# Conditioned token mixing followed by a top-two mixture-of-experts feed-forward layer

A Trainium2 kernel in raw Bass, and a series of changes to it. Each change is traced through the code, then its result is given.

TensorE mixes each tile of x with condition weights fetched by index, while a router picks two of eight experts per token and VectorE turns their ranks into slot lists. The mixed rows and the softmax gates go to xf_dram and gates_dram, and src_row and dst_row name, for each of the forty slot tiles, the row to fetch and the row of out to update. For each expert gpsimd issues gathers for five tiles of rows, TensorE runs the gated feed-forward on weights split into high and low parts, and ScalarE, or VectorE for the last expert, scales the result by the gate. The first seven experts are scatter-added into out, which starts as a copy of x; the last expert's prior rows are gathered, summed on VectorE and stored. Each engine has its own instruction stream, and explicit semaphores order them against each other and against the DMAs.

## The inputs

The reference program's inputs, by name, type and shape:

~~~text
x: float32 [32, 64, 512]
itok_B_1_198: int32 [32]
L0_cond_weights: float32 [200, 64, 64]
L0_ffn_Wr: float32 [8, 512]
L0_ffn_Wg: float32 [8, 352, 512]
L0_ffn_Wu: float32 [8, 352, 512]
L0_ffn_Wd: float32 [8, 512, 352]
~~~

## The kernel

This version passes the check below. Parts that the changes do not touch are left out, as marked.

~~~python
from contextlib import ExitStack
import concourse.bass as bass
from concourse import mybir
B, C, D, H = 32, 64, 64, 512
N = B * D
S = 200
E, I = 8, 352
TOP = 2
CAP = int(1.25 * (N * TOP / E))
P = 128
TT = N // P
KH = H // P
KI = (I + P - 1) // P
IP = KI * P
IR = I - (KI - 1) * P
TPE = CAP // P
NT = E * TPE
A = TOP * TT
Q = 32
PLACED = B // 2
CQ = P // PLACED
CP = C // CQ
FAR = 100000
UNIT = [(k * 2 * I, (k + 1) * 2 * I) for k in range(KH)] + [(KH * 2 * I, KH * 2 * I + KI * H)]
NU = len(UNIT)
DOWN = UNIT[-1][0]
WC = UNIT[-1][1]
XR = 4
NM = TT // 2
HALF = TT // 2
AQ = 8
BEFORE_RANKS = 4
W0_EARLY = 1
LG = ((0, 3), (3, 5), (5, 7), (7, NM))
GATED = 2 * LG[1][1]
EARLY_PAIRS = 2
WARM_UP = 10
KEEP_WARM = 18
BASE = TPE - 1
WIDE = BASE * P
PART = I - 2 * P
MIX = P - PART
REST = PART - MIX
SQ = 32
CROSSED = 2
# ... lines 46 to 49 left out
I32 = mybir.dt.int32
U32 = mybir.dt.uint32
U16 = mybir.dt.uint16
ALU = mybir.AluOpType
ACT = mybir.ActivationFunctionType
AX = mybir.AxisListType.X
def build(nc, x, cond, wcond, wr, wgu, wd, out):
    xf_dram = nc.dram_tensor("xf_dram", (N + 1, H), F32, kind="Internal").ap()
    gates_dram = nc.dram_tensor("gates_dram", (N + 1, E), F32, kind="Internal").ap()
    ctx = ExitStack()
    with ctx:
        def sb(name, shape, dt=F32):
            return ctx.enter_context(nc.sbuf_tensor(name, shape, dt))
        def pb(name):
            return ctx.enter_context(nc.psum_tensor(name, [P, 512], F32))
        def pb2(name):
            return ctx.enter_context(nc.psum_tensor(name, [P, 2, 512], F32))
        def sem(name):
            return ctx.enter_context(nc.semaphore(name))
# ... lines 69 to 73 left out
        iota_q = sb("iota_q", [P, P, AQ], F16)
        iota_t = sb("iota_t", [P, NT, A], F16)
        number = sb("number", [P, NT, A], F16)
        spare = sb("spare", [P, NT])
        carry = sb("carry", [P, E, A + 1])
        condb = sb("condb", [P, HALF + 1], I32)
        row_i = sb("row_i", [P, 1], I32)
        part_i = sb("part_i", [P, 2], I32)
        part = sb("part", [P, 2])
        cidx = sb("cidx", [P, HALF + 1], U32)
        wq = sb("wq", [P, TT, D])
        wr_sb = sb("wr_sb", [P, KH, Q])
        turned_sb = sb("turned_sb", [P, XR, KH, P])
        xrT = sb("xrT", [P, 2, 2 * P])
        xr = sb("xr", [P, TT, E])
# ... lines 89 to 91 left out
        v8 = sb("v8", [P, TT, 8])
        i8 = sb("i8", [P, TT, 8], U32)
        ohp = sb("ohp", [P, E, A + 1], BF16)
        oh = ohp[:, :, 1:A + 1]
# ... lines 96 to 102 left out
        slot = sb("slot", [P, A], I32)
        slot_i = sb("slot_i", [P, 2, A], I32)
        slot_tp = sb("slot_tp", [P, 2, A], F16)
        pick_t = sb("pick_t", [P, NT, A], F16)
        odd = sb("odd", [P, NT], U32)
        token = sb("token", [P, NT], U32)
        empty = sb("empty", [P, NT])
        src_row = sb("src_row", [P, NT], U32)
        dst_row = sb("dst_row", [P, NT], U32)
        src_turn = sb("src_turn", [P, E - CROSSED, BASE], U32)
        raw = sb("raw", [P, WC])
        w = sb("w", [P, 2, 2, WC], F32R)
        xhi = sb("xhi", [P, 3, H], F32R)
        xlo = sb("xlo", [P, 3, H], F32R)
        g_sb = sb("g_sb", [P, WIDE])
        h_sb = sb("h_sb", [P, IP])
        hhi = sb("hhi", [P, 3, IP], F32R)
        hlo = sb("hlo", [P, 3, IP], F32R)
        gate = sb("gate", [P, TT, E])
        gate_g = sb("gate_g", [P, TPE, E])
        pick_p = (turned_sb[:, :, :, :].rearrange("p r k c -> p (r k c)").bitcast(F16)
                  .rearrange("p (g q a) -> p g q a", q=P, a=AQ))
        with nc.sbuf_tensor("x_sb", [P, TT, H], F32) as x_sb,                 nc.sbuf_tensor("xf_sb", [P, TT, H], F32) as xf_sb:
            pass
        xhi4 = sb("xhi4", [P, KH, WIDE], F32R)
        xlo4 = sb("xlo4", [P, KH, WIDE], F32R)
        hhi4 = sb("hhi4", [P, KI, WIDE], F32R)
        hlo4 = sb("hlo4", [P, KI, WIDE], F32R)
        h4 = sb("h4", [P, WIDE])
        h4_last = sb("h4_last", [P, WIDE])
        w_rest = sb("w_rest", [P, 2, KH, 2, REST], F32R)
        xg = sb("xg", [P, TPE, H])
        y_sb = sb("y_sb", [P, TPE, H])
        squares = sb("squares", [P, H // SQ, BASE, SQ])
        tile_row = slot_i[:, :, :].rearrange("p c a -> p (c a)")[:, 0:NT].bitcast(U32)
        wsel_sb = xf_sb[:, :, :].rearrange("p j h -> p (j h)")[:, TT * H - CP * D:TT * H]
        low_banks = [pb(f"bank{n}") for n in range(4)]
        ps_lg = pb2("bank4_5")
        ps_last = pb2("bank6_7")
        bank = low_banks + [ps_lg[:, 0, :], ps_lg[:, 1, :], ps_last[:, 0, :], ps_last[:, 1, :]]
        ps_tT = ps_xf = bank[0:XR]
        ps_xrT, ps_xr = bank[6:8]
        ps_total = bank[6][:, 0:E * (A + 1)]
        ps_slot = bank[6][:, 512 - NT:512]
        ps_rank = bank[7][:, 0:E * A]
        ps_hT, ps_xT, ps_y = bank[7], bank[2], bank[0:2]
        consts = sem("consts")
        CONSTS = 17
        IDENT = 3
        RANKS = 12
        pad_ok = sem("pad_ok")
        warm_clear = sem("warm_clear")
        cond_in = sem("cond_in")
        wr_in = sem("wr_in")
        x_in = [sem(f"x_in{m}") for m in range(NM)]
        part_ok = sem("part_ok")
# ... lines 159 to 187 left out
        lists_ok = sem("lists_ok")
        out_init = sem("out_init")
        raw_in = [sem(f"raw_in{u}") for u in range(NU)]
        whi_ok = sem("whi_ok")
# ... lines 192 to 202 left out
        silu_ok = sem("silu_ok")
        h_ok = sem("h_ok")
        hT_ps = sem("hT_ps")
        hhi_ok = sem("hhi_ok")
        hlo_ok = sem("hlo_ok")
        y_ps = sem("y_ps")
        rest_clear = sem("rest_clear")
        rest_copy = sem("rest_copy")
        rest_ok = sem("rest_ok")
        acc_ps = sem("acc_ps")
        silu4_ok = sem("silu4_ok")
        prod_ok = sem("prod_ok")
        hhi4_ok = sem("hhi4_ok")
        hlo4_ok = sem("hlo4_ok")
        down_ps = sem("down_ps")
        y_ok = sem("y_ok")
        prior_in = [sem(f"prior_in{t}") for t in range(TPE)]
        y_last_ok = sem("y_last_ok")
        y_out = [sem(f"y_out{t}") for t in range(TPE)]
        block = ctx.enter_context(nc.Block())
        x_t = x.rearrange("(j p) h -> p j h", p=P)
        xf_t = xf_dram[0:N, :].rearrange("(p j) h -> p j h", j=TT)
        TURN_DVE = [1, 2, 5, 6, 9]
        TURN_ACT = [j for j in range(TT) if j not in TURN_DVE]
        def group_of(j):
            return [g for g, (a, b) in enumerate(LG) if a * 2 <= j < b * 2][0]
        def lg_view(a, b):
            banks, first = (ps_lg, 0) if b <= LG[2][1] * 2 else (ps_last, LG[3][0] * 2)
            return (banks[:, :, (a - first) // 2 * E:(b - first) // 2 * E]
                    .rearrange("p o (j e) -> p j o e", e=E))
        def lg_of(j):
            return lg_view(j // 2 * 2, j // 2 * 2 + 2)[:, 0, j % 2, :]
        def gate_up_banks(s):
            return bank[3:5] if s == 1 else bank[5:7]
        def x_buffer(s):
            return 2 if s == TPE - 1 else s % 2
        def prior_rows(t):
            if t < BASE:
                return turned_sb[:, t, :, :].rearrange("p k c -> p (k c)")
            return pick_t[:, :, :].rearrange("p t a -> p (t a)")[:, 0:2 * H].bitcast(F32)
        def passed_over(eng, e, full, short):
            more_there = eng.value_load(more[0:1, e:e + 1])
            with eng.If(more_there > 0):
                full()
            with eng.Else():
                short()
        def turn_bank(t):
            return bank[(2, 5, 6, 2)[t]]
        def y_bank(e, t):
            return bank[t % 2 if e == 0 else t % 3]
        def fifth_turns(e):
            return 2 * TPE + e - 1
        def turned_rows(e, t):
            rows = turn_bank(t)[:, :] if e < CROSSED else xg[:, t, :]
            return rows.rearrange("p (k c) -> p k c", k=KH)
        MIXED, REMAINDER, GATE_0, UP_0, GATE_1, UP_1 = range(6)
        ACC_BANK = (bank[3], bank[4], bank[5], bank[6], bank[3], bank[4])
        ACCS, SILUS, PRODS, HALVES, DOWNS = 7, 5, 4, 4, 6
        LEFT, RIGHT = slice(0, H // 2), slice(H // 2, H)
        @block.sync
        def _(sp):
            def load_x(m):
                js = slice(m * 2, m * 2 + 2)
                sp.dma_start(x_sb[:, js, :], x_t[:, js, :]).then_inc(x_in[m], 16)
            sp.dma_start(condb[:, :], cond[:, :]).then_inc(cond_in, 16)
            load_x(0)
            load_x(1)
            sp.dma_start(wr_sb[:, :, :], wr[:, :, :]).then_inc(wr_in, 16)
            for m in range(2, NM):
                load_x(m)
            sp.dma_start(xf_dram[N:N + 1, :], x[0:1, :]).then_inc(xf_out, 16)
            sp.dma_start(gates_dram[N:N + 1, :], x[0:1, 0:E]).then_inc(gates_out, 16)
            def place(j):
                sp.dma_start(wq[:, j, :], wsel_sb[(j - HALF) * 2 * CQ:(j - HALF + 1) * 2 * CQ, :]
                             .rearrange("q (c d) -> q c d", d=D)).then_inc(placed[group_of(j) - 1], 16)
            sp.wait_ge(wsel_in, 16)
            for j in range(HALF, TT):
                place(j)
            def load_unit(e, u):
                a, b = UNIT[u]
                if u < KH:
                    sp.dma_start(raw[:, a:b], wgu[bass.ds(e, 1), u * P:(u + 1) * P, :]
                                 .rearrange("o p i -> (o p) i")).then_inc(raw_in[u], 16)
                else:
                    full = (KI - 1) * P
                    sp.dma_start(raw[:, a:a + (KI - 1) * H].rearrange("p (c h) -> p c h", c=KI - 1),
                                 wd[bass.ds(e, 1), 0:full, :]
                                 .rearrange("o (c p) h -> p (o c) h", p=P)).then_inc(raw_in[u], 16)
                    sp.dma_start(raw[0:IR, a + (KI - 1) * H:b], wd[bass.ds(e, 1), full:I, :]
                                 .rearrange("o p h -> (o p) h")).then_inc(raw_in[u], 16)
            sp.wait_ge(pad_ok, 1)
            for u in range(KH):
                load_unit(0, u)
            for m in range(NM - 1):
                sp.wait_ge(xf_ok, m * 2 + 2)
                sp.dma_start(xf_t[:, m * 2:m * 2 + 2, :],
                             xf_sb[:, m * 2:m * 2 + 2, :]).then_inc(xf_out, 16)
            for j in range(TT - 2, TT):
                sp.wait_ge(xf_ok, j + 1)
                sp.dma_start(xf_t[:, j:j + 1, :], xf_sb[:, j:j + 1, :]).then_inc(xf_out, 16)
            sp.wait_ge(gates_ok, 2)
            sp.dma_start(gates_dram[0:N, :].rearrange("(p j) e -> p j e", j=TT),
                         gate[:, :, :]).then_inc(gates_out, 16)
            load_unit(0, KH)
            sp.wait_ge(xg_in[0], 16)
            for u in range(NU):
                sp.wait_ge(wlo0_ok, u + 1)
                load_unit(1, u)
            for t in range(TPE):
                sp.wait_ge(xg_in[t], 16)
            for q in range(TT // XR):
                rows = slice(q * XR * P, (q + 1) * XR * P)
                sp.dma_start(out[rows, :], x[rows, :]).then_inc(out_init, 16)
            sp.dma_start(out[N:N + CAP, :], x[0:CAP, :]).then_inc(out_init, 16)
            def cross(e):
                for a in range(BASE):
                    if a == 0:
                        sp.wait_ge(squares_ok, BASE * (e - CROSSED + 1))
                    sp.dma_start(xg[:, a, :],
                                 squares[a * SQ:(a + 1) * SQ, :, :, :]
                                 .rearrange("i (q k) t j -> i q (k t j)", q=P // SQ)
                                 ).then_inc(crossed_in[a], 16)
            for e in range(2, E):
                for u in range(NU):
                    if u == KH and e > CROSSED:
                        cross(e)
                    sp.wait_ge(wlo_ok, (e - 2) * NU + u + 1)
                    load_unit(e, u)
                    if u == 0 and e == CROSSED + 1:
                        cross(CROSSED)
            for t in range(TPE):
                sp.wait_ge(y_out[t], 16 * E)
        @block.gpsimd
        def _(pool):
            nc.gpsimd.iota(row_i[:, :], [[0, 1]], base=0,
                           channel_multiplier=1).then_inc(consts, 1)
            nc.gpsimd.memset(ident[:, :], 0.0).then_inc(consts, 1)
            pool.wait_ge(consts, 2)
            nc.gpsimd.affine_select(out=ident[:, :], in_=ident[:, :], compare_op=ALU.not_equal,
                                    fill=1.0, base=0, pattern=[[-1, P]],
                                    channel_multiplier=1).then_inc(consts, 1)
            pool.wait_ge(cidx_ok, 2)
            nc.gpsimd.indirect_dma_start(
                out=wsel_sb[:, :], out_offset=None,
                in_=wcond.rearrange("(r c) d -> r (c d)", c=CP),
                in_offset=bass.IndirectOffsetOnAxis(ap=cidx[:, HALF:HALF + 1], axis=0),
            ).then_inc(wsel_in, 16)
            for j in range(HALF):
                nc.gpsimd.indirect_dma_start(
                    out=wq[:, j, :], out_offset=None, in_=wcond[:, :],
                    in_offset=bass.IndirectOffsetOnAxis(ap=cidx[:, j:j + 1], axis=0),
                ).then_inc(row_in[group_of(j)], 16)
            nc.gpsimd.memset(ones[:, :], 1.0).then_inc(consts, 1)
            nc.gpsimd.memset(upper[:, :], 1.0).then_inc(consts, 1)
            pool.wait_ge(consts, IDENT + 2)
            nc.gpsimd.affine_select(out=upper[:, :], in_=upper[:, :], compare_op=ALU.is_ge,
                                    fill=0.0, base=0, pattern=[[1, P]],
                                    channel_multiplier=-1).then_inc(consts, 1)
            nc.gpsimd.iota(iota_e[:, :], [[1, E]], base=0, channel_multiplier=0,
                           allow_small_or_imprecise_dtypes=True).then_inc(consts, 1)
            nc.gpsimd.memset(carry[:, :, :], 1.0).then_inc(consts, 1)
            pool.wait_ge(consts, IDENT + 5)
            nc.gpsimd.tensor_copy(upper_odd[:, :], upper[:, :]).then_inc(consts, 1)
            nc.gpsimd.memset(carry[:, :, 0:1], 0.0).then_inc(consts, 1)
            pool.wait_ge(consts, IDENT + 7)
            nc.gpsimd.memset(upper_odd[0:C, C:P], 0.0).then_inc(consts, 1)
            pool.wait_ge(consts, RANKS - 1)
            nc.gpsimd.memset(upper_odd[C:P, 0:C], 1.0).then_inc(consts, 1)
            pool.wait_ge(consts, RANKS)
            for t, pattern, base, step in (
                    (iota_t[:, :, :], [[1, NT], [0, A]], 0, 0),
                    (number[:, :, :], [[0, NT], [0, TOP], [-1, TT]], N, -TT),
                    (iota_q[:, :, :], [[1, P], [0, AQ]], 0, 0),
                    (spare[:, :], [[0, E], [P, TPE]], N - N // TT, 1)):
                nc.gpsimd.iota(t, pattern, base=base, channel_multiplier=step,
                               allow_small_or_imprecise_dtypes=True).then_inc(consts, 1)
            nc.gpsimd.memset(h_sb[:, I:IP], 0.0).then_inc(consts, 1)
            pool.wait_ge(lists_ok, 1)
            pool.wait_ge(xf_out, 16 * (TT // 2 + 2))
            def filled(n):
                return dict(bounds_check=N - 1, oob_is_err=False) if n >= TPE else {}
            def gather(n):
                e, t = n // TPE, n % TPE
                if e > CROSSED and t == BASE:
                    pool.wait_ge(xT_ps, fifth_turns(e - 1))
                elif e > CROSSED:
                    pool.wait_ge(xlo_ok, n - TPE + 1)
                elif e > 0:
                    pool.wait_ge(xT_ps, n - TPE + 1)
                if e > 0 and t == BASE:
                    pool.wait_ge(xg_in[BASE], 16 * e)
                rows = src_row[:, n:n + 1]
                if e >= CROSSED and t < BASE:
                    rows = src_turn[:, e - CROSSED, t:t + 1]
                nc.gpsimd.indirect_dma_start(
                    out=xg[:, t, :], out_offset=None, in_=xf_dram[:, :],
                    in_offset=bass.IndirectOffsetOnAxis(ap=rows, axis=0), **filled(n),
                ).then_inc(xg_in[t], 16)
            def gather_gates(n):
                if n >= TPE:
                    pool.wait_ge(y_ok, n - TPE + 1)
                    if n % TPE == BASE:
                        pool.wait_ge(gate_in[BASE], 16 * (n // TPE))
                nc.gpsimd.indirect_dma_start(
                    out=gate_g[:, n % TPE, :], out_offset=None, in_=gates_dram[:, :],
                    in_offset=bass.IndirectOffsetOnAxis(ap=src_row[:, n:n + 1], axis=0),
                    **filled(n),
                ).then_inc(gate_in[n % TPE], 16)
            def scattered(experts):
                for q in range(TPE):
                    pool.wait_ge(y_out[q], 16 * experts)
            def gather_prior(t):
                n = NT - TPE + t
                nc.gpsimd.indirect_dma_start(
                    out=prior_rows(t), out_offset=None, in_=out[:, :],
                    in_offset=bass.IndirectOffsetOnAxis(ap=dst_row[:, n:n + 1], axis=0),
                ).then_inc(prior_in[t], 16)
            def store(t):
                n = NT - TPE + t
                pool.wait_ge(y_last_ok, t + 1)
                nc.gpsimd.indirect_dma_start(
                    out=out[:, :], in_=y_sb[:, t, :], in_offset=None,
                    out_offset=bass.IndirectOffsetOnAxis(ap=dst_row[:, n:n + 1], axis=0),
                    **filled(n),
                ).then_inc(y_out[t], 16)
            def scatter(n):
                if n % TPE == 0 and n > 0:
                    scattered(n // TPE)
                pool.wait_ge(y_ok, n + 1)
                nc.gpsimd.indirect_dma_start(
                    out=out[:, :], in_=y_sb[:, n % TPE, :], in_offset=None,
                    out_offset=bass.IndirectOffsetOnAxis(ap=dst_row[:, n:n + 1], axis=0),
                    compute_op=ALU.add,
                ).then_inc(y_out[n % TPE], 16)
            for n in range(TPE):
                gather(n)
            nc.gpsimd.memset(h4_last[PART:P, :], 0.0).then_inc(rest_clear, 1)
            pool.wait_ge(gates_out, 32)
            for n in range(TPE):
                gather_gates(n)
            pool.wait_ge(lists_ok, 2)
            for n in range(TPE, 2 * TPE):
                gather(n)
            pool.wait_ge(out_init, 16 * (TT // XR + 1))
            pool.wait_ge(lists_ok, 3)
            for n in range(2 * TPE, 3 * TPE - 1):
                gather(n)
            for n in range(TPE):
                scatter(n)
                gather_gates(n + TPE)
            for e in range(1, E - 1):
                for n in range((e + 2) * TPE - 1, min((e + 3) * TPE - 1, NT)):
                    gather(n)
                for n in range(e * TPE, (e + 1) * TPE):
                    scatter(n)
                    gather_gates(n + TPE)
            scattered(E - 1)
            for t in range(TPE):
                gather_prior(t)
            for t in range(TPE):
                store(t)
        @block.scalar
        def _(act):
            def xf_copy(n, s):
                act.wait_ge(xf_ps, n + 1)
                nc.scalar.activation(xf_sb[:, bass.ds(n, 1), 0:H], ps_xf[s][:, :].unsqueeze(1),
                                     ACT.Copy).then_inc(xf_ok, 1)
            for j in TURN_ACT:
                act.wait_ge(tT_ps, j + 1)
                if j >= XR:
                    act.wait_ge(xrT_ps, j // 2 - 1)
                nc.scalar.activation(turned_sb[:, j % XR, :, :],
                                     ps_tT[j % XR][:, :].rearrange("p (k c) -> p k c", k=KH),
                                     ACT.Copy).then_inc(tT_act_ok, 1)
            def w_high(u, half, e):
# ... lines 478 to 485 left out
            def exps(h):
                act.wait_ge(sub_ok, (1, 3)[h])
                js = (slice(0, GATED), slice(GATED, TT))[h]
                nc.scalar.activation(ex[:, js, :], lg[:, js, :], ACT.Exp).then_inc(ex_ok, 1)
            for n in range(2):
                xf_copy(n, n)
            exps(0)
            for n in range(2, XR):
                xf_copy(n, n)
            for u in range(W0_EARLY):
                w_high(u, 0, 0)
            for n in range(XR, XR + 2):
                xf_copy(n, n - XR)
            exps(1)
            for n in range(XR + 2, 2 * XR):
                xf_copy(n, n - XR)
            with act.Fori(2, TT // XR) as i:
                for s in range(XR):
                    xf_copy(i * XR + s, s)
            for u in range(W0_EARLY, KH):
                w_high(u, 0, 0)
            def x_high(s):
                act.wait_ge(xT_ps, s + 1)
                nc.scalar.activation(xhi[:, x_buffer(s), :], ps_xT[:, :],
                                     ACT.Copy).then_inc(xhi_ok, 1)
            def base_x_high(e, t, n):
                if e < CROSSED:
                    act.wait_ge(xT_ps, e * TPE + t + 1)
                else:
                    act.wait_ge(crossed_in[t], 16 * (e - CROSSED + 1))
                    act.wait_ge(acc_ps, ACCS * (e - 2) + UP_1 + 1)
                nc.scalar.activation(xhi4[:, :, t * P:(t + 1) * P], turned_rows(e, t),
                                     ACT.Copy).then_inc(xhi_ok, n)
            def fifth_x_high(e):
                act.wait_ge(xT_ps, fifth_turns(e))
                nc.scalar.activation(xhi[:, 2, :], ps_xT[:, :], ACT.Copy).then_inc(xhi_ok, 1)
            def y_scale(e, t, n, ps_ok, count):
                act.wait_ge(ps_ok, count)
                act.wait_ge(y_out[t], e * 16)
                act.wait_ge(gate_in[t], (e + 1) * 16)
                nc.scalar.activation(y_sb[:, t, :], y_bank(e, t)[:, :], ACT.Copy,
                                     scale=gate_g[:, t, e:e + 1]).then_inc(y_ok, n)
# ... lines 528 to 548 left out
            def h_high(c, n):
                source = h4_last if c == KI - 1 else h4
                nc.scalar.activation(hhi4[:, c, :], source[:, :], ACT.Copy).then_inc(hhi4_ok, n)
# ... lines 552 to 554 left out
                def next_w_high(u):
                    if e + 1 < E:
                        w_high(u, 1 - half, e + 1)
# ... lines 558 to 616 left out
            def with_fifth():
                first_expert(BASE - 1, 1)
                first_expert(BASE, 1)
# ... lines 620 to 623 left out
        def _(dve):
            nc.vector.memset(warm[:, :], 0.0).then_inc(warm_clear, 1)
            dve.wait_ge(consts, 1)
            nc.vector.tensor_scalar(part_i[:, 0:1], row_i[:, :], CQ - 1, None,
                                    ALU.bitwise_and).then_inc(part_ok, 1)
            nc.vector.tensor_scalar(part_i[:, 1:2], row_i[:, :], C - 1, None,
                                    ALU.bitwise_and).then_inc(part_ok, 1)
            dve.wait_ge(part_ok, 2)
            nc.vector.tensor_copy(part[:, :], part_i[:, :]).then_inc(part_ok, 1)
# ... lines 633 to 640 left out
            chain = [0]
            def link(ins):
                chain[0] += 1
                ins.then_inc(route, 1)
                dve.wait_ge(route, chain[0])
            def turn_copy(j):
                dve.wait_ge(tT_ps, j + 1)
                if j >= XR:
                    dve.wait_ge(xrT_ps, j // 2 - 1)
                nc.vector.tensor_copy(
                    turned_sb[:, j % XR, :, :],
                    ps_tT[j % XR][:, :].rearrange("p (k c) -> p k c", k=KH)).then_inc(tT_dve_ok, 1)
            def xrT_copy(m):
                dve.wait_ge(xrT_ps, m + 1)
                nc.vector.tensor_copy(xrT[:, m % 2, :], ps_xrT[:, 0:2 * P]).then_inc(xrT_ok, 1)
            def xr_sum(m):
                dve.wait_ge(xr_ps, m + 1)
                parts = ps_xr[:, 0:2 * P].rearrange("p (j k c) -> p j c k", j=2, k=KH)
                nc.vector.reduce_sum(xr[:, m * 2:m * 2 + 2, :], parts[:, :, 0:E, :],
                                     AX).then_inc(xr_ok, 1)
            def top_two(g):
                dve.wait_ge(lg_ps, g + 1)
                tiles_of = range(LG[g][0] * 2, LG[g][1] * 2)
                for j in tiles_of:
                    last = nc.vector.max(v8[:, j, :], lg_of(j))
                link(last)
                for j in tiles_of:
                    last = nc.vector.max_index(i8[:, j, :], v8[:, j, :], lg_of(j))
                last.then_inc(top_ok, 1)
                dve.wait_ge(top_ok, g + 1)
            top = i8[:, :, 0:TOP].rearrange("p j c -> p c j")
            def one_hot(h):
                js = slice(h * HALF, (h + 1) * HALF)
                wide = [P, E, TOP, HALF]
                nc.vector.tensor_tensor(
                    oh.rearrange("p e (c j) -> p e c j", c=TOP)[:, :, :, js],
                    iota_e[:, :].unsqueeze(2).unsqueeze(3).broadcast_to(wide),
                    top[:, :, js].unsqueeze(1).broadcast_to(wide),
                    ALU.is_equal).then_inc(oh_ok, 1)
# ... lines 680 to 689 left out
            def subtract(a, b):
                nc.vector.tensor_tensor(lg[:, a:b, :].rearrange("p (j o) e -> p j o e", o=2),
                                        lg_view(a, b),
                                        v8[:, a:b, 0:1].rearrange("p (j o) e -> p j o e", o=2)
                                        .broadcast_to([P, (b - a) // 2, 2, E]),
                                        ALU.subtract).then_inc(sub_ok, 1)
            def gates(h):
                a, b = ((0, GATED), (GATED, TT))[h]
                dve.wait_ge(ex_ok, h + 1)
                link(nc.vector.reduce_sum(sm[:, a:b], ex[:, a:b, :], AX))
                link(nc.vector.reciprocal(sm[:, a:b], sm[:, a:b]))
                nc.vector.tensor_tensor(gate[:, a:b, :], ex[:, a:b, :],
                                        sm[:, a:b].unsqueeze(2).broadcast_to([P, b - a, E]),
                                        ALU.mult).then_inc(gates_ok, 1)
# ... lines 704 to 720 left out
            def flat(t):
                return t[:, :, :].rearrange("p e a -> p (e a)")
            link(nc.vector.tensor_tensor_scan(flat(run), flat(carry),
                                              ps_total, 0.0,
                                              ALU.mult, ALU.add))
            link(nc.vector.tensor_tensor(rk[:, :, :], run[:, :, 0:A], within, ALU.add))
            link(nc.vector.tensor_tensor(rk[:, :, :], rk[:, :, :], oh, ALU.mult))
            link(nc.vector.reduce_sum(r1[:, :], rk[:, :, :].rearrange("p e a -> p a e"), AX))
            nc.vector.tensor_scalar(over[:, :], r1[:, :], float(CAP), float(FAR),
                                    ALU.is_gt, ALU.mult)
            link(nc.vector.scalar_tensor_tensor(
                slot_f[:, :].rearrange("p (c j) -> p c j", c=TOP), top, float(CAP),
                r1[:, :].rearrange("p (c j) -> p c j", c=TOP), ALU.mult, ALU.add))
            link(nc.vector.scalar_tensor_tensor(slot[:, :], over[:, :], -1.0, slot_f[:, :],
                                                ALU.add, ALU.add))
            nc.vector.tensor_scalar(slot_i[:, 0, :], slot[:, :], P.bit_length() - 1, None,
                                    ALU.arith_shift_right)
            link(nc.vector.tensor_scalar(slot_i[:, 1, :], slot[:, :], P - 1, None, ALU.bitwise_and))
            nc.vector.tensor_copy(slot_tp[:, :, :], slot_i[:, :, :]).then_inc(slot_ok, 1)
            dve.wait_ge(slot_ok, 1)
            wide = [P, NT, A]
            link(nc.vector.tensor_tensor(pick_t[:, :, :], iota_t[:, :, :],
                                         slot_tp[:, 0, :].unsqueeze(1).broadcast_to(wide),
                                         ALU.is_equal))
            nc.vector.tensor_tensor(pick_t[:, :, :], pick_t[:, :, :], number[:, :, :],
                                    ALU.mult).then_inc(what_ok, 1)
            for q in range(A // AQ):
                nc.vector.tensor_tensor(
                    pick_p[:, q, :, :], iota_q[:, :, :],
                    slot_tp[:, 1, q * AQ:(q + 1) * AQ].unsqueeze(1).broadcast_to([P, P, AQ]),
                    ALU.is_equal).then_inc(pick_ok, 1)
            nc.vector.tensor_scalar(more[:, :].unsqueeze(2), run[0:1, :, A:A + 1],
                                    -float((TPE - 1) * P), 0.0,
                                    ALU.add, ALU.max).then_inc(more_ok, 1)
            def w0_low(u):
                a, b = UNIT[u]
                dve.wait_ge(whi_ok, u + 1)
                nc.vector.tensor_tensor(w[:, 0, 1, a:b], raw[:, a:b], w[:, 0, 0, a:b].bitcast(F32),
                                        ALU.subtract).then_inc(wlo0_ok, 1)
            for u in range(W0_EARLY):
                w0_low(u)
            dve.wait_ge(slot_ps, 1)
            got = ps_slot
            nc.vector.tensor_scalar(src_row[:, :], got, -1.0, float(N), ALU.mult,
                                    ALU.add).then_inc(lists_ok, 1)
            nc.vector.scalar_tensor_tensor(empty[:, :], got, 0.0, spare[:, :], ALU.is_equal,
                                           ALU.mult)
            dve.wait_ge(lists_ok, 1)
            nc.vector.tensor_scalar(tile_row, src_row[:, :], TT - 1, P.bit_length() - 1,
                                    ALU.bitwise_and, ALU.logical_shift_left)
            nc.vector.tensor_scalar(odd[:, :], src_row[:, :], 1, C.bit_length() - 1,
                                    ALU.bitwise_and, ALU.logical_shift_left)
            link(nc.vector.tensor_scalar(token[:, :], src_row[:, :], TT.bit_length() - 1, None,
                                         ALU.logical_shift_right))
            link(nc.vector.tensor_tensor(token[:, :], token[:, :], odd[:, :], ALU.bitwise_xor))
            link(nc.vector.tensor_tensor(token[:, :], token[:, :], tile_row,
                                         ALU.bitwise_or))
            nc.vector.tensor_tensor(dst_row[:, :], token[:, :], empty[:, :],
                                    ALU.add).then_inc(lists_ok, 1)
            for u in range(W0_EARLY, KH):
                w0_low(u)
            by_tile = src_row[:, :].rearrange("p (e t) -> p e t", t=TPE)
            for a in range(BASE):
                for t in range(BASE):
                    last = nc.vector.tensor_copy(
                        src_turn[a * SQ:(a + 1) * SQ, :, t:t + 1],
                        by_tile[t * SQ:(t + 1) * SQ, CROSSED:E, a:a + 1])
            last.then_inc(lists_ok, 1)
            def x_low(s):
                b = x_buffer(s)
                dve.wait_ge(xhi_ok, s + 1)
                nc.vector.tensor_tensor(xlo[:, b, :], ps_xT[:, :], xhi[:, b, :].bitcast(F32),
                                        ALU.subtract).then_inc(xlo_ok, 1)
            def base_x_low(e, t, n):
                dve.wait_ge(xhi_ok, e * TPE + t + 1)
                cols = slice(t * P, (t + 1) * P)
                nc.vector.tensor_tensor(xlo4[:, :, cols], turned_rows(e, t),
                                        xhi4[:, :, cols].bitcast(F32),
                                        ALU.subtract).then_inc(xlo_ok, n)
            def fifth_x_low(e):
                dve.wait_ge(xhi_ok, e * TPE + TPE)
                nc.vector.tensor_tensor(xlo[:, 2, :], ps_xT[:, :], xhi[:, 2, :].bitcast(F32),
                                        ALU.subtract).then_inc(xlo_ok, 1)
# ... lines 804 to 815 left out
            def token_product(ps_up):
                nc.vector.tensor_tensor(h_sb[:, 0:2 * P], g_sb[:, PART:I], ps_up[:, 0:2 * P],
                                        ALU.mult)
                return nc.vector.tensor_tensor(h_sb[:, 2 * P:I], g_sb[:, 0:PART],
                                               ps_up[:, 2 * P:I], ALU.mult)
# ... lines 821 to 840 left out
                def next_w_low(u):
                    if e + 1 < E:
                        w_low(u, e + 1)
                def turn_squares(t):
                    if e + 1 < E:
                        dve.wait_ge(xg_in[t], 16 * (e + 2))
                        if e + 1 > CROSSED:
                            dve.wait_ge(crossed_in[t], 16 * (e - CROSSED + 1))
                        nc.vector.transpose(squares[:, :, t, :],
                                            xg[:, t, :].rearrange("p (i b) -> p b i", i=SQ)
                                            ).then_inc(squares_ok, 1)
                def h_low(c, n):
                    source = h4_last if c == KI - 1 else h4
                    nc.vector.tensor_tensor(hlo4[:, c, :], source[:, :],
                                            hhi4[:, c, :].bitcast(F32),
                                            ALU.subtract).then_inc(hlo4_ok, n)
                def last_y(t, n, count):
                    dve.wait_ge(down_ps, down + count)
                    dve.wait_ge(y_out[t], 16 * e)
                    dve.wait_ge(gate_in[t], 16 * (e + 1))
                    dve.wait_ge(prior_in[t], 16)
                    nc.vector.scalar_tensor_tensor(
                        y_sb[:, t, :], y_bank(e, t)[:, :], gate_g[:, t, e:e + 1],
                        prior_rows(t), ALU.mult, ALU.add).then_inc(y_last_ok, n)
# ... lines 865 to 939 left out
            def with_fifth():
                first_expert(BASE - 1, 1)
                first_expert(BASE, 1)
# ... lines 943 to 946 left out
        def _(pe):
            def turned(j):
                if j in TURN_ACT:
                    pe.wait_ge(tT_act_ok, TURN_ACT.index(j) + 1)
                else:
                    pe.wait_ge(tT_dve_ok, TURN_DVE.index(j) + 1)
            def x_tile_turn(j):
                pe.wait_ge(x_in[j // 2], 16)
                if j >= XR:
                    turned(j - XR)
                for k in range(KH):
                    last = nc.tensor.transpose(ps_tT[j % XR][:, k * P:(k + 1) * P],
                                               x_sb[:, j, k * P:(k + 1) * P], ident[:, :])
                last.then_inc(tT_ps, 1)
            def router(m):
                for j in (m * 2, m * 2 + 1):
                    turned(j)
                if m >= 1:
                    pe.wait_ge(xrT_ok, m)
                r = m * 2 % XR
                for k in range(KH):
                    last = nc.tensor.matmul(ps_xrT[k * Q:(k + 1) * Q, 0:2 * P]
# ... lines 969 to 971 left out
            def turn(m):
                pe.wait_ge(xrT_ok, m + 1)
                if m >= 1:
                    pe.wait_ge(xr_ok, m)
                for j in range(2):
                    last = nc.tensor.transpose(ps_xr[:, j * P:(j + 1) * P],
                                               xrT[:, m % 2, j * P:(j + 1) * P], ident[:, :])
                last.then_inc(xr_ps, 1)
            def quadrants(j):
                low, high = slice(0, C), slice(C, P)
                return ((low, low), (high, high)) if j % 2 == 0 else ((low, high), (high, low))
# ... lines 983 to 997 left out
            def condition(j):
                if j >= XR:
                    pe.wait_ge(xf_ok, j - XR + 2)
                for q in (0, 1):
                    for n in (j, j + 1):
                        rows, cols = quadrants(n)[q]
                        last = nc.tensor.matmul(ps_xf[n % XR][cols, :], wq[rows, n, :],
                                                x_sb[rows, n, :], start=True, stop=True)
                last.then_inc(xf_ps, 2)
# ... lines 1007 to 1057 left out
            def x_turn(e, t, n, ps):
                pe.wait_ge(xg_in[t], (e + 1) * 16)
                for k in range(KH):
                    chunk = xg[:, t, k * P:(k + 1) * P]
                    if e >= CROSSED:
                        chunk = xg[:, t, :].rearrange("p (f k) -> p k f", k=KH)[:, k, :]
                    last = nc.tensor.transpose(ps[:, k * P:(k + 1) * P], chunk, ident[:, :])
                last.then_inc(xT_ps, n)
# ... lines 1066 to 1101 left out
            def token_down(ps, half, b, cs):
                def of(t):
                    return lambda c: t[:, b, c * P:(c + 1) * P]
                return down(ps, half, of(hhi), of(hlo), cs, KI - 1 in cs)
# ... lines 1106 to 1115 left out
            def turn_h():
                for c in range(KI):
                    last = nc.tensor.transpose(ps_hT[:, c * P:(c + 1) * P],
                                               h_sb[:, c * P:(c + 1) * P], ident[:, :])
                return last
            def first_turn_h(s, n):
                pe.wait_ge(h_ok, s + 1)
                turn_h().then_inc(hT_ps, n)
            def first_x_turn(s):
                if s > 0:
                    pe.wait_ge(xlo_ok, s)
                x_turn(0, s, 1, ps_xT)
# ... lines 1128 to 1157 left out
                def columns(what, k, part):
                    o = UNIT[k][0] + first_column[what]
                    return w[:, half, part, o:o + P]
# ... lines 1161 to 1175 left out
                    def together(k):
                        return nc.tensor.matmul(ACC_BANK[REMAINDER][:, :],
                                                w_rest[:, half, k, :, :]
                                                .rearrange("p l c -> p (l c)"),
                                                xhi4[:, k, :], start=(k == 0), stop=(k == KH - 1))
# ... lines 1181 to 1186 left out
                def of(part, t):
                    return lambda c: part[:, c, t * P:(t + 1) * P]
                def y_bank_free(t):
                    if t < 3:
                        pe.wait_ge(y_ok, e * TPE)
                    elif e + 1 == E:
                        pe.wait_ge(y_last_ok, t - 2)
                    else:
                        pe.wait_ge(y_ok, e * TPE + t - 2)
# ... lines 1196 to 1258 left out
            def with_fifth():
                first_expert(BASE - 1, 1)
                first_expert(BASE, 1)
# ... lines 1262 to 1264 left out
def kernel(x, itok_B_1_198, L0_cond_weights, L0_ffn_Wr, L0_ffn_Wg, L0_ffn_Wu, L0_ffn_Wd):
# ... lines 1266 to 1284 left out
    ins = [nc.dram_tensor(name, a.shape, mybir.dt.from_np(a.dtype), kind="ExternalInput").ap()
           for name, a in arrays.items()]
    out = nc.dram_tensor("out", (N + CAP, H), F32, kind="ExternalOutput").ap()
# ... lines 1288 to 1291 left out
~~~

## The check

Each version is built for the chip and then run in the instruction-level simulator with its race detector on. The run must end, and the outputs must be finite and agree with the reference within bounds. A version can fail by a data race (a PSUM bank conflict among them), a semaphore race, a deadlock, NaN or inf, wrong values, a read of memory that it has not written, or a refusal by the build. The simulator fills memory that was never written with NaN and refuses most reads of bytes that still belong to an earlier tile.

## Change 1, to the kernel above

~~~diff
--- before.py
+++ after.py
@@ -134,7 +134,6 @@
         xg = sb("xg", [P, TPE, H])
         y_sb = sb("y_sb", [P, TPE, H])
         squares = sb("squares", [P, H // SQ, BASE, SQ])
-        tile_row = slot_i[:, :, :].rearrange("p c a -> p (c a)")[:, 0:NT].bitcast(U32)
         wsel_sb = xf_sb[:, :, :].rearrange("p j h -> p (j h)")[:, TT * H - CP * D:TT * H]
         low_banks = [pb(f"bank{n}") for n in range(4)]
         ps_lg = pb2("bank4_5")
@@ -221,7 +220,7 @@
         y_out = [sem(f"y_out{t}") for t in range(TPE)]
         block = ctx.enter_context(nc.Block())
         x_t = x.rearrange("(j p) h -> p j h", p=P)
-        xf_t = xf_dram[0:N, :].rearrange("(p j) h -> p j h", j=TT)
+        xf_t = xf_dram[0:N, :].rearrange("(j p) h -> p j h", p=P)
         TURN_DVE = [1, 2, 5, 6, 9]
         TURN_ACT = [j for j in range(TT) if j not in TURN_DVE]
         def group_of(j):
@@ -301,7 +300,7 @@
                 sp.wait_ge(xf_ok, j + 1)
                 sp.dma_start(xf_t[:, j:j + 1, :], xf_sb[:, j:j + 1, :]).then_inc(xf_out, 16)
             sp.wait_ge(gates_ok, 2)
-            sp.dma_start(gates_dram[0:N, :].rearrange("(p j) e -> p j e", j=TT),
+            sp.dma_start(gates_dram[0:N, :].rearrange("(j p) e -> p j e", p=P),
                          gate[:, :, :]).then_inc(gates_out, 16)
             load_unit(0, KH)
             sp.wait_ge(xg_in[0], 16)
@@ -313,7 +312,6 @@
             for q in range(TT // XR):
                 rows = slice(q * XR * P, (q + 1) * XR * P)
                 sp.dma_start(out[rows, :], x[rows, :]).then_inc(out_init, 16)
-            sp.dma_start(out[N:N + CAP, :], x[0:CAP, :]).then_inc(out_init, 16)
             def cross(e):
                 for a in range(BASE):
                     if a == 0:
@@ -371,9 +369,9 @@
             pool.wait_ge(consts, RANKS)
             for t, pattern, base, step in (
                     (iota_t[:, :, :], [[1, NT], [0, A]], 0, 0),
-                    (number[:, :, :], [[0, NT], [0, TOP], [-1, TT]], N, -TT),
+                    (number[:, :, :], [[0, NT], [0, TOP], [-P, TT]], N, -1),
                     (iota_q[:, :, :], [[1, P], [0, AQ]], 0, 0),
-                    (spare[:, :], [[0, E], [P, TPE]], N - N // TT, 1)):
+                    (spare[:, :], [[0, E], [P, TPE]], 0, 1)):
                 nc.gpsimd.iota(t, pattern, base=base, channel_multiplier=step,
                                allow_small_or_imprecise_dtypes=True).then_inc(consts, 1)
             nc.gpsimd.memset(h_sb[:, I:IP], 0.0).then_inc(consts, 1)
@@ -443,7 +441,7 @@
             pool.wait_ge(lists_ok, 2)
             for n in range(TPE, 2 * TPE):
                 gather(n)
-            pool.wait_ge(out_init, 16 * (TT // XR + 1))
+            pool.wait_ge(out_init, 16 * (TT // XR))
             pool.wait_ge(lists_ok, 3)
             for n in range(2 * TPE, 3 * TPE - 1):
                 gather(n)
@@ -766,15 +764,9 @@
             nc.vector.scalar_tensor_tensor(empty[:, :], got, 0.0, spare[:, :], ALU.is_equal,
                                            ALU.mult)
             dve.wait_ge(lists_ok, 1)
-            nc.vector.tensor_scalar(tile_row, src_row[:, :], TT - 1, P.bit_length() - 1,
-                                    ALU.bitwise_and, ALU.logical_shift_left)
-            nc.vector.tensor_scalar(odd[:, :], src_row[:, :], 1, C.bit_length() - 1,
-                                    ALU.bitwise_and, ALU.logical_shift_left)
-            link(nc.vector.tensor_scalar(token[:, :], src_row[:, :], TT.bit_length() - 1, None,
-                                         ALU.logical_shift_right))
-            link(nc.vector.tensor_tensor(token[:, :], token[:, :], odd[:, :], ALU.bitwise_xor))
-            link(nc.vector.tensor_tensor(token[:, :], token[:, :], tile_row,
-                                         ALU.bitwise_or))
+            link(nc.vector.tensor_scalar(odd[:, :], src_row[:, :], 1, C, ALU.logical_shift_right,
+                                         ALU.bitwise_and))
+            link(nc.vector.tensor_tensor(token[:, :], src_row[:, :], odd[:, :], ALU.bitwise_xor))
             nc.vector.tensor_tensor(dst_row[:, :], token[:, :], empty[:, :],
                                     ALU.add).then_inc(lists_ok, 1)
             for u in range(W0_EARLY, KH):
~~~

The change renumbers the rows of xf_dram and gates_dram tile by tile, shortens the dst_row arithmetic, and drops the fill of out[N:N + CAP, :] together with its share of the out_init wait. Two things are to be checked: whether xf_t, the gates_dram store, number and dst_row agree on one numbering, and whether every row of out that scatter and gather_prior read has been written.

`xf_t` and the `gates_dram` store both put pair (p, j) at row j * 128 + p. `number` becomes N - p - 128 * j, so `src_row` is that row. `odd` is bit 7 of it moved to bit 6, and the xor swaps the 64-row halves of odd tiles, as `quadrants` does. The four agree.

Four DMAs bring `out_init` to 64, and `16 * (TT // XR)` is 64, so the wait passes with rows 0 to 2047 of `out` written. An empty slot has `src_row` = 2048, `odd` = 0 and `empty` = 128 * t + p, so its `dst_row` is 2048 + 128 * t + p. With 5120 slots for 4096 assignments, at least 1024 slots are empty. `scatter` has no bounds check and its add reads those rows; `gather_prior` reads them for the last expert's empty slots, also without a bounds check.

The removed DMA was the write of these rows, so the reads of `out` meet the simulator's NaN fill. `scatter` works row by row and `store` drops rows above N - 1, so a chip's token rows would not be harmed.

Verdict: it produces NaN or inf.

Result: the version produced NaN or inf.

~~~text
NonfiniteError: out has 60928 nan elements, 92.96875% of the runs that the gather moves
~~~

## Change 2, to the kernel above

~~~diff
--- before.py
+++ after.py
@@ -301,7 +301,7 @@
                 sp.wait_ge(xf_ok, j + 1)
                 sp.dma_start(xf_t[:, j:j + 1, :], xf_sb[:, j:j + 1, :]).then_inc(xf_out, 16)
             sp.wait_ge(gates_ok, 2)
-            sp.dma_start(gates_dram[0:N, :].rearrange("(p j) e -> p j e", j=TT),
+            sp.dma_start(gates_dram[0:N, :].rearrange("(j p) e -> p j e", p=P),
                          gate[:, :, :]).then_inc(gates_out, 16)
             load_unit(0, KH)
             sp.wait_ge(xg_in[0], 16)
~~~

The change stores gate into gates_dram with row j * P + p for partition p of tile j, where it was p * TT + j. Two things are to be checked: whether the row that gather_gates fetches through src_row belongs to the token that gather fetches from xf_dram, and whether the store still fills every row of gates_dram[0:N, :] before gates_out reaches 32.

`number` holds N - 16 * p - j for partition p of tile j, so `src_row` is 16 * p + j. `xf_t` keeps `"(p j) h -> p j h"`, and `gather` fetches that pair's features from that row. `gather_gates` uses `src_row` on `gates_dram`, where the pair now lies at 128 * j + p. For partition 1 of tile 0, `src_row` is 16: row 16 of `xf_dram` is that pair, but row 16 of `gates_dram` is `gate` of partition 16, tile 0. The fetched gates belong to another token.

The store itself is complete: 128 * j + p covers rows 0 to 2047 once, row N is filled from `x[0:1, 0:E]`, and the two DMAs give the 32 that `pool.wait_ge(gates_out, 32)` asks for.

So the features and `dst_row` are right while `y_scale` multiplies by `gate_g[:, t, e:e + 1]` of a different token. The rows coincide only where 15 * p = 127 * j, at (0, 0) and (127, 15). Nearly every expert contribution carries a wrong weight, and the values are wrong.

Verdict: it gives wrong values.

Result: the version gave wrong values.

~~~text
output 0 (32, 64, 512): relative error 9.882e-01 (under 2e-2 is asked for); farthest at (13, 54, 363): -296.4078674316406 for 514.443603515625
~~~

## Change 3, to the kernel above

~~~diff
--- before.py
+++ after.py
@@ -443,7 +443,7 @@
             pool.wait_ge(lists_ok, 2)
             for n in range(TPE, 2 * TPE):
                 gather(n)
-            pool.wait_ge(out_init, 16 * (TT // XR + 1))
+            pool.wait_ge(out_init, 16 * (TT // XR))
             pool.wait_ge(lists_ok, 3)
             for n in range(2 * TPE, 3 * TPE - 1):
                 gather(n)
~~~

The change lowers by 16 the out_init value that gpsimd waits for ahead of its first scatter; the DMAs that increment out_init stay as they are. Two things are to be checked: whether the new value implies that all token rows of out have landed, and whether the fill of out[N:N + CAP, :] is ordered before any scatter that dst_row sends there.

`sp` issues five DMAs in a row with `.then_inc(out_init, 16)`: four of 512 token rows and then the fill of `out[N:N + CAP, :]`, with no wait between them, for a total of 80. gpsimd now waits for 16 * 4 = 64. The Trainium skill's page "DMA: Bandwidth & Descriptors" states that completion is not in order of issue and that a later DMA's increments can fill the count of an earlier one on a shared semaphore. So 64 can be met by the four token copies, or by three of them and the fill. The value does not imply that all token rows have landed.

Where the four token copies supply the 64, the fill may still be in flight. The later gpsimd waits before the first `scatter` are `lists_ok`, `xT_ps` in gathers 10 to 13, and `y_ok`, which say nothing of it. `scatter` can then add into rows from N up while the plain copy writes them.

The wait has more than one possible set of producers and orders neither region before the accumulating DMAs. This is a semaphore race at the `out_init` wait.

Verdict: it fails with a semaphore race.

Result: the version failed with a semaphore race.

~~~text
SemaphoreRace: Pool (I-336) waits for semaphore $148 out_init >= 64, which can be met by SP (I-117) (incremented it to 16), SP (I-118) (incremented it to 32), SP (I-119) (incremented it to 48), SP (I-120) (incremented it to 64) and also by SP (I-118) (incremented it to 32), SP (I-119) (incremented it to 48), SP (I-120) (incremented it to 64), SP (I-121) (incremented it to 80): on hardware the wait may pass after either.
~~~

## Change 4, to the kernel above

~~~diff
--- before.py
+++ after.py
@@ -221,7 +221,7 @@
         y_out = [sem(f"y_out{t}") for t in range(TPE)]
         block = ctx.enter_context(nc.Block())
         x_t = x.rearrange("(j p) h -> p j h", p=P)
-        xf_t = xf_dram[0:N, :].rearrange("(p j) h -> p j h", j=TT)
+        xf_t = xf_dram[0:N, :].rearrange("(j p) h -> p j h", p=P)
         TURN_DVE = [1, 2, 5, 6, 9]
         TURN_ACT = [j for j in range(TT) if j not in TURN_DVE]
         def group_of(j):
@@ -301,7 +301,7 @@
                 sp.wait_ge(xf_ok, j + 1)
                 sp.dma_start(xf_t[:, j:j + 1, :], xf_sb[:, j:j + 1, :]).then_inc(xf_out, 16)
             sp.wait_ge(gates_ok, 2)
-            sp.dma_start(gates_dram[0:N, :].rearrange("(p j) e -> p j e", j=TT),
+            sp.dma_start(gates_dram[0:N, :].rearrange("(j p) e -> p j e", p=P),
                          gate[:, :, :]).then_inc(gates_out, 16)
             load_unit(0, KH)
             sp.wait_ge(xg_in[0], 16)
@@ -371,9 +371,9 @@
             pool.wait_ge(consts, RANKS)
             for t, pattern, base, step in (
                     (iota_t[:, :, :], [[1, NT], [0, A]], 0, 0),
-                    (number[:, :, :], [[0, NT], [0, TOP], [-1, TT]], N, -TT),
+                    (number[:, :, :], [[0, NT], [0, TOP], [-P, TT]], N, -1),
                     (iota_q[:, :, :], [[1, P], [0, AQ]], 0, 0),
-                    (spare[:, :], [[0, E], [P, TPE]], N - N // TT, 1)):
+                    (spare[:, :], [[0, E], [P, TPE]], 0, 1)):
                 nc.gpsimd.iota(t, pattern, base=base, channel_multiplier=step,
                                allow_small_or_imprecise_dtypes=True).then_inc(consts, 1)
             nc.gpsimd.memset(h_sb[:, I:IP], 0.0).then_inc(consts, 1)
@@ -766,15 +766,9 @@
             nc.vector.scalar_tensor_tensor(empty[:, :], got, 0.0, spare[:, :], ALU.is_equal,
                                            ALU.mult)
             dve.wait_ge(lists_ok, 1)
-            nc.vector.tensor_scalar(tile_row, src_row[:, :], TT - 1, P.bit_length() - 1,
-                                    ALU.bitwise_and, ALU.logical_shift_left)
-            nc.vector.tensor_scalar(odd[:, :], src_row[:, :], 1, C.bit_length() - 1,
-                                    ALU.bitwise_and, ALU.logical_shift_left)
-            link(nc.vector.tensor_scalar(token[:, :], src_row[:, :], TT.bit_length() - 1, None,
-                                         ALU.logical_shift_right))
-            link(nc.vector.tensor_tensor(token[:, :], token[:, :], odd[:, :], ALU.bitwise_xor))
-            link(nc.vector.tensor_tensor(token[:, :], token[:, :], tile_row,
-                                         ALU.bitwise_or))
+            link(nc.vector.tensor_scalar(odd[:, :], src_row[:, :], 1, C, ALU.logical_shift_right,
+                                         ALU.bitwise_and))
+            link(nc.vector.tensor_tensor(token[:, :], src_row[:, :], odd[:, :], ALU.bitwise_xor))
             nc.vector.tensor_tensor(dst_row[:, :], token[:, :], empty[:, :],
                                     ALU.add).then_inc(lists_ok, 1)
             for u in range(W0_EARLY, KH):
~~~

The change renumbers the rows of xf_dram and gates_dram tile by tile, with number, spare and the arithmetic from src_row to dst_row rewritten to suit. Two things are to be checked: whether xf_t, the gates_dram store and number give each token the same row, and whether token and empty give dst_row the right token for filled slots and a row in out[N:N + CAP, :] for empty ones.

`xf_t` and the `gates_dram` store both place partition p of tile j at row 128 * j + p, which covers 0 to 2047 once. `number` is N - p - 128 * j, an integer from 1 to 2048 and exact in F16, so `src_row` = N - `number` is that same row. `xf_out` still reaches 160 before the row gathers and `gates_out` 32 before the gate gathers. One numbering serves all three.

For a filled slot, `odd` is `(src_row >> 1) & 64`, which is 64 exactly when j is odd. The xor exchanges the halves of odd tiles, which is the swap that `quadrants` makes, so `token` is right; `empty` is 0 there. For an empty slot `src_row` is 2048, `odd` is 0 and `spare` gives 128 * t + p, so `dst_row` runs from 2048 to 2687, within N + CAP = 2688.

Each `link` waits for its own write before the next read. Both linked instructions and their waits stand between the write of `empty` and its read for `dst_row`. The fill of those rows stays, with five increments against the wait for 80, so every row that `dst_row` names has been written.

Verdict: it passes the check.

Result: the version passed the check.

## Change 5, on top of change 4

~~~diff
--- before.py
+++ after.py
@@ -134,7 +134,6 @@
         xg = sb("xg", [P, TPE, H])
         y_sb = sb("y_sb", [P, TPE, H])
         squares = sb("squares", [P, H // SQ, BASE, SQ])
-        tile_row = slot_i[:, :, :].rearrange("p c a -> p (c a)")[:, 0:NT].bitcast(U32)
         wsel_sb = xf_sb[:, :, :].rearrange("p j h -> p (j h)")[:, TT * H - CP * D:TT * H]
         low_banks = [pb(f"bank{n}") for n in range(4)]
         ps_lg = pb2("bank4_5")
@@ -221,7 +220,7 @@
         y_out = [sem(f"y_out{t}") for t in range(TPE)]
         block = ctx.enter_context(nc.Block())
         x_t = x.rearrange("(j p) h -> p j h", p=P)
-        xf_t = xf_dram[0:N, :].rearrange("(j p) h -> p j h", p=P)
+        xf_t = xf_dram[0:N, :].rearrange("(p j) h -> p j h", j=TT)
         TURN_DVE = [1, 2, 5, 6, 9]
         TURN_ACT = [j for j in range(TT) if j not in TURN_DVE]
         def group_of(j):
~~~

The change deletes the tile_row view of slot_i and returns xf_t to row p * TT + j for partition p of tile j. Two things are to be checked: whether no instruction left in build uses tile_row, and whether the row of xf_dram that src_row names holds the token that gates_dram and dst_row associate with the same number.

`tile_row` was only a view of `slot_i`. In the version it starts from, `odd` is computed from `src_row`, `token` from `src_row` and `odd`, and `dst_row` from `token` and `empty`; none of the three takes `tile_row`. The tensor `slot_i` itself stays. Deleting the view changes no instruction of this chain.

`number` is N - p - 128 * j, so `src_row` is 128 * j + p, and the `gates_dram` store uses `"(j p) e -> p j e"`, the same row. `xf_t` now writes the pair to row 16 * p + j. Take partition 1 of tile 0: `src_row` is 1, `gates_dram` row 1 holds its gates, and `dst_row` is 1 because `(1 >> 1) & 64` is 0. Row 1 of `xf_dram` was written from partition 0 of tile 1, whose `src_row` is 128 and whose token is 128 ^ 64 = 192.

So the expert's result for token 192's features is scaled by token 1's gate and added to token 1. The two row formulas agree only at (0, 0) and (127, 15). The other 2046 rows are mismatched, and the values are wrong.

Verdict: it gives wrong values.

Result: the version gave wrong values.

~~~text
output 0 (32, 64, 512): relative error 1.410e+00 (under 2e-2 is asked for); farthest at (23, 51, 335): -325.27197265625 for 613.3538818359375
~~~
